# A change to a kernel

A Trainium2 kernel in Tile for eight cores. Each change is traced through the code before it is run; then its result is given, and at the end why.

## The inputs

From the reference program:

~~~python
kernel_name = 'mk_vit_tower_postln_d1_tok_img1024_r4_4dbc27'
~~~

The reference program's inputs, by name, type and shape, before any split over the cores:

~~~text
x: bfloat16 [8, 3, 256, 256]
L0_tok_scharr: bfloat16 [2, 1, 3, 3]
L0_attn_Wq: bfloat16 [256, 256]
L0_attn_bq: bfloat16 [256]
L0_attn_Wk: bfloat16 [256, 256]
L0_attn_bk: bfloat16 [256]
L0_attn_Wv: bfloat16 [256, 256]
L0_attn_bv: bfloat16 [256]
L0_ffn_Wr: bfloat16 [256, 8]
L0_ffn_W1: bfloat16 [8, 256, 1024]
L0_ffn_W2: bfloat16 [8, 1024, 256]
~~~

## The kernel

This version passes the check below.

~~~python
from concourse import mybir
import concourse.bass as bass
from concourse.libnrt import PhysicalAddress, get_dma_mask_from_physical, logical_to_physical_core_id
ALU = mybir.AluOpType
ACT = mybir.ActivationFunctionType
AX = mybir.AxisListType
ET = mybir.EngineType
F32, F16, BF16 = mybir.dt.float32, mybir.dt.float16, mybir.dt.bfloat16
U32, I32 = mybir.dt.uint32, mybir.dt.int32
GROUP = [list(range(8))]
CORES = ("core_a", "core_b", "hbm")
SW = (128, 64, 128)
S0 = (0, 128, 192)
NS = sum(SW)
CAP = 320
EPS = 1e-5
NEG = -1.0e30
EXT2 = 0x9C009C00
SL = [slice(0, 128), slice(128, 256)]
CLAMPED = "the values are clamped on the vector engine before they are stored"
def _gray_scale():
    import numpy as np
    w = np.array([0.2989, 0.587, 0.114])
    best = None
    for m in range(1024, 2048):
        beta = w[1] / m
        q = w / beta
        sh = np.array([2.0 ** max(0, int(np.floor(np.log2(2047 / v)))) for v in q])
        n = np.round(q * sh) / sh
        err = np.max(np.abs(n * beta / w - 1))
        if best is None or err < best[0]:
            best = (err, n, beta)
    return best[1], best[2]
GN, GB = _gray_scale()
def input_shard_spec():
    return {
        "x": (CORES, None, None, None),
        "L0_ffn_W1": (CORES, None, None),
        "L0_ffn_W2": (CORES, None, None),
    }
def kernel(tc, ins, outs):
    with tc.sbuf_pool(name="sb", bufs=1) as sb, tc.psum_pool(name="ps", bufs=1) as ps, \
            tc.manual_schedule(engines={ET.PE, ET.DVE, ET.Activation, ET.Pool}):
        _body(tc, tc.nc, ins, outs[0], sb, ps)
def _body(tc, nc, ins, out, sb, ps):
    x = ins["x"]
    v, s, g, pe = nc.vector, nc.scalar, nc.gpsimd, nc.tensor
    def T(name, shape, dt=F32):
        return sb.tile(shape, dt, name=name, tag=name)
    def bank(i, shape, name, dt=F32):
        return ps.tile(shape, dt, name=name, tag=f"bank{i}")
    xt = [T(f"xt{n}", [128, 3, 256], BF16) for n in range(2)]
    xv = x[0].rearrange("c (n p) w -> n p c w", p=128)
    ksc = T("ksc", [128, 18], BF16)
    nc.sync.dma_start(out=xt[0][:], in_=xv[0])
    nc.scalar.dma_start(out=ksc[:], in_=ins["L0_tok_scharr"].rearrange("a b c d -> (b a c d)").unsqueeze(0).broadcast_to((128, 18)))
    nc.sync.dma_start(out=xt[1][:], in_=xv[1])
    W = {k: T(k, [128, 2, 256], BF16) for k in ("Wq", "Wk", "Wv")}
    wr = T("wr", [128, 2, 8], BF16)
    bqc = T("bqc", [128, 2], BF16)
    bvc = T("bvc", [128, 2], BF16)
    nc.sync.dma_start(out=wr[:], in_=ins["L0_ffn_Wr"].rearrange("(k p) e -> p k e", p=128))
    for k in ("Wk", "Wq", "Wv"):
        nc.sync.dma_start(out=W[k][:], in_=ins["L0_attn_" + k].rearrange("(k p) d -> p k d", p=128))
    nc.sync.dma_start(out=bqc[:], in_=ins["L0_attn_bq"].rearrange("(k p) -> p k", p=128))
    nc.sync.dma_start(out=bvc[:], in_=ins["L0_attn_bv"].rearrange("(k p) -> p k", p=128))
    w1 = T("w1", [128, 2, 1024], BF16)
    nc.sync.dma_start(out=w1[:], in_=ins["L0_ffn_W1"][0].rearrange("(k p) f -> p k f", p=128))
    w2 = T("w2", [128, 8, 256], BF16)
    nc.sync.dma_start(out=w2[:], in_=ins["L0_ffn_W2"][0].rearrange("(k p) d -> p k d", p=128))
    ohs = T("ohs", [128, 2, 8], BF16)
    oha = T("oha", [128, 8, 2, 8], BF16)
    tb = [T(f"tb{i}", [128, 256], BF16) for i in range(2)]
    rows = [T(f"rows{i}", [128, 8, 256], BF16) for i in range(2)]
    eo = [T(f"eo{t}", [SW[t], 256], BF16) for t in range(3)]
    ea = [T(f"ea{t}", [128, 8, 256], BF16) for t in range(3)]
    ob = [T(f"ob{i}", [128, 256], BF16) for i in range(2)]
    oa = [T(f"oa{i}", [128, 8, 256], BF16) for i in range(2)]
    zz = T("zz", [128, 512], BF16)
    v.memset(zz[:], 0.0)
    dact = T("dact", [128, 1])
    g.memset(dact[:], 0.0)
    s.activation(dact[:], dact[:], ACT.Exp)
    wn = [0]
    def warm(n, b, cols=512):
        wn[0] += 1
        dum = bank(b, [128, 512], f"dum{wn[0]}")
        for _ in range(n):
            pe.matmul(dum[:, :cols], lhsT=zz[:, 0:128], rhs=zz[:, :cols], start=True, stop=True)
    dif = T("dif", [128, 130], F16)
    g.iota(dif[:], [[-1, 130]], base=2, channel_multiplier=1, allow_small_or_imprecise_dtypes=True)
    idif = T("idif", [128, 128], F16)
    g.iota(idif[:], [[-1, 128]], base=0, channel_multiplier=1, allow_small_or_imprecise_dtypes=True)
    G = [T(f"G{n}", [128, 258], F16) for n in range(2)]
    e8 = T("e8", [128, 128], I32)
    k16 = T("k16", [128, 1], I32)
    for n in range(2):
        g.memset(G[n][:, 0:1], 0.0)
        g.memset(G[n][:, 257:258], 0.0)
    for i in range(2):
        g.memset(oa[i][:].bitcast(U32), 0)
    dgr = T("dgr", [128, 3, 128], F16)
    for c in range(3):
        v.tensor_scalar(dgr[:, c, :], idif[:], 0.0, float(GN[c]), ALU.is_equal, ALU.mult)
    dm = T("dm", [128, 130], F16)
    v.tensor_scalar(dm[:], dif[:], 1.0, None, ALU.is_equal)
    id16 = T("id16", [128, 128], F16)
    v.tensor_scalar(id16[:], idif[:], 0.0, None, ALU.is_equal)
    idb = T("idb", [128, 128], BF16)
    v.tensor_scalar(idb[:], idif[:], 0.0, None, ALU.is_equal)
    negm = T("negm", [128, 128], BF16)
    v.tensor_scalar(negm[:], idif[:], 0.0, NEG, ALU.is_lt, ALU.mult)
    ones = T("ones", [128, 128], BF16)
    v.memset(ones[:], 1.0)
    uo = T("uo", [128, 128], F16)
    v.tensor_scalar(uo[:], idif[:], 0.0, -1.0, ALU.is_ge, ALU.mult)
    v.scalar_tensor_tensor(uo[:], id16[:], -1000.0, uo[:], ALU.mult, ALU.add)
    ustr = T("ustr", [128, 128], BF16)
    v.tensor_scalar(ustr[:], idif[:], 0.0, None, ALU.is_lt)
    ext = T("ext", [128, 2, 264], F16)
    v.memset(ext[:, :, 0:256].bitcast(U32), EXT2)
    kf = T("kf", [128, 18])
    v.tensor_copy(kf[:], ksc[:])
    B = T("B", [128, 3, 2, 130], F16)
    BP = [T(f"BP{k}", [128, 3, 2, 130], F16) for k in range(2)]
    kv = ksc[:].rearrange("p (o dy dx) -> p dy dx o", o=2, dy=3)
    for k, dy, pieces in ((0, 0, [slice(0, 3)]), (1, 2, [slice(d, d + 1) for d in range(3)])):
        for dxs in pieces:
            n = dxs.stop - dxs.start
            g.affine_select(BP[k][:, dxs], kv[:, dy, dxs].unsqueeze(3).broadcast_to((128, n, 2, 130)),
                            pattern=[[0, n], [0, 2], [-1, 130]], compare_op=ALU.is_equal, fill=0.0, base=2 - dy, channel_multiplier=1)
    for o in range(2):
        for dx in range(3):
            col = kf[:, o * 9 + 3 + dx:o * 9 + 4 + dx]
            if o == 1 and dx > 0:
                s.activation(B[:, dx, o, :], dm[:], ACT.Copy, scale=col)
            else:
                v.tensor_scalar(B[:, dx, o, :], dm[:], col, None, ALU.mult)
    g.iota(e8[:], [[-1, 128]], base=128, channel_multiplier=1)
    g.iota(k16[:], [[0, 1]], base=0, channel_multiplier=1)
    warm(5, 5)
    gp = [bank(0, [128, 256], "gp0"), bank(7, [128, 256], "gp1")]
    for n in range(2):
        for c in range(3):
            pe.matmul(gp[n][:], lhsT=dgr[:, c, :], rhs=xt[n][:, c, :], start=(c == 0), stop=(c == 2))
        s.activation(G[n][:, 1:257], gp[n][:], ACT.Copy, scale=0.5 * float(GB))
    v.tensor_tensor(B[:], B[:], BP[0][:], ALU.add)
    for k in range(2):
        v.tensor_scalar(ext[:, k, SL[k]], id16[:], -1.0 / 256, None, ALU.add)
    for dx in range(3):
        v.tensor_tensor(B[:, dx], B[:, dx], BP[1][:, dx], ALU.add)
    pid = v.partition_id()
    v.tensor_scalar(e8[:], e8[:], 7, None, ALU.bitwise_and)
    v.tensor_scalar(k16[:], k16[:], 8, None, ALU.bitwise_and)
    ei = T("ei", [128, 128], F16)
    v.tensor_scalar(ei[:], e8[:], 0.0, None, ALU.is_equal)
    tpre = T("tpre", [128, 128], BF16)
    v.scalar_tensor_tensor(tpre[:], idif[:], 0.0, ei[:], ALU.is_le, ALU.mult)
    tneg = T("tneg", [128, 2, 8], F16)
    sg = T("sg", [128, 2])
    v.tensor_scalar(sg[:, 1:2], k16[:], 8.0, None, ALU.is_ge)
    v.tensor_scalar(sg[:, 1:2], sg[:, 1:2], 2.0, -1.0, ALU.mult, ALU.add)
    v.scalar_tensor_tensor(sg[:, 0:1], idif[:, 0:1], 120.0, sg[:, 1:2], ALU.is_lt, ALU.mult)
    v.tensor_scalar(tneg[:, 0, :], ei[:, 0:8], sg[:, 0:1], None, ALU.mult)
    v.tensor_scalar(tneg[:, 1, :], ei[:, 0:8], sg[:, 1:2], -1.0, ALU.mult, ALU.mult)
    with tc.collective(replica_groups=GROUP, sems=8,
                       shared_outs=[oha[:]] + [b[:] for b in rows + oa] + [ea[t][:SW[t]] for t in range(3)]) as cc:
        sems = list(cc.sems)
        def bcast(dst, src, pat):
            sem = sems.pop(0)
            inc = cc.remote_dma_broadcast_einops(dst[:src.shape[0]], src[:], remote_sem=sem, repeat=pat)
            cc.wait_inc(sem, inc, acquire=[dst[:src.shape[0]]])
        bvf = T("bvf", [128, 2])
        g.tensor_copy(bvf[:], bvc[:])
        mps = bank(3, [128, 2, 256], "mps")
        M = T("M", [128, 2, 256], F16)
        cps = bank(6, [128, 32], "cps")
        csum = cps[:, 0:8]
        cq = T("cq", [128, 2])
        cb = T("cb", [128, 2, 128], F16)
        def m_mm(a):
            for k in range(2):
                pe.matmul(mps[:, a, :], lhsT=W["Wq"][:, k, SL[a]], rhs=W["Wk"][:, k, :], start=(k == 0), stop=(k == 1))
        def c_mm():
            for a in range(2):
                for k in range(2):
                    pe.matmul(cps[:, 8 + a:9 + a], lhsT=W["Wk"][:, k, SL[a]], rhs=bqc[:, k:k + 1], start=(k == 0), stop=(k == 1))
            for k in range(2):
                pe.matmul(csum, lhsT=ones[:], rhs=wr[:, k, :], start=(k == 0), stop=(k == 1))
            s.activation(cq[:], cps[:, 8:10], ACT.Copy, scale=1.0 / 16)
            for k in range(2):
                g.tensor_copy(cb[:, k, :], cq[:, k:k + 1].broadcast_to((128, 128)))
        hT = T("hT", [128, 2, 256], F16)
        hTb = T("hTb", [128, 2, 256], F16)
        cv = [[bank(i, [128, 2, 128], f"cv{i}") for i in p] for p in ((1, 2), (4, 5))]
        def conv(h):
            for d in range(2):
                for dx in range(3):
                    pe.matmul(cv[h][d][:], lhsT=G[h][:, d * 128 + dx: d * 128 + dx + 128],
                              rhs=B[:, dx, :, 1:129], start=(dx == 0), stop=False)
                for dx in range(3):
                    c, u = (127, 0) if h == 0 else (0, 129)
                    pe.matmul(cv[h][d][:, :, c:c + 1], lhsT=G[1 - h][:, d * 128 + dx: d * 128 + dx + 128],
                              rhs=B[:, dx, :, u:u + 1], start=False, stop=(dx == 2))
                with nc.allow_low_precision(reason="sum of two magnitudes, rounded once to fp16"):
                    v.tensor_reduce(hT[:, d, SL[h]], cv[h][d][:].rearrange("p o s -> p s o"),
                                    AX.X, ALU.add, apply_absolute_value=True)
        iota8 = T("iota8", [128, 8], U32)
        g.iota(iota8[:], [[1, 8]], base=0, channel_multiplier=0)
        iotas = T("iotas", [128, NS + 1], F16)
        g.iota(iotas[:], [[1, NS + 1]], base=-1001, channel_multiplier=0, allow_small_or_imprecise_dtypes=True)
        iotar = T("iotar", [128, NS + 1], F16)
        g.iota(iotar[:], [[-1, NS + 1]], base=NS - 1001, channel_multiplier=0, allow_small_or_imprecise_dtypes=True)
        cst = T("cst", [128, 8, 3])
        bnd = T("bnd", [128, 25])
        for t in range(3):
            g.iota(cst[:, :, t], [[384, 8]], base=S0[t] - 1536, channel_multiplier=1, allow_small_or_imprecise_dtypes=True)
            g.iota(bnd[:, 0:24].rearrange("p (e t) -> p e t", t=3)[:, :, t], [[384, 8]], base=S0[t] - 1536, channel_multiplier=0,
                   allow_small_or_imprecise_dtypes=True)
        g.memset(bnd[:, 24:25], 1536.0)
        cbase = T("cbase", [128, 2, 8])
        csign = T("csign", [128, 2, 8])
        for n in range(2):
            g.iota(cbase[:, n, :], [[384, 8]], base=-1536 + (CAP - 1) * n, channel_multiplier=0, allow_small_or_imprecise_dtypes=True)
            g.memset(csign[:, n, :], 1.0 - 2.0 * n)
        onesh = T("onesh", [128, 128], F16)
        g.memset(onesh[:], 1.0)
        rgi = T("rgi", [1, 18], I32)
        g.memset(rgi[:, 16:17], 1)
        g.memset(rgi[:, 17:18], -1)
        rgc = T("rgc", [1, 49], I32)
        g.memset(rgc[:, 0:1], 1)
        nhalf = T("nhalf", [128, 1])
        g.memset(nhalf[:], -0.5)
        ones16 = T("ones16", [128, 16])
        g.memset(ones16[:], 1.0)
        wvt = T("wvt", [128, 2, 264], F16)
        wvps = bank(3, [128, 2, 256], "wvps")
        gps = [[bank(b, [128, 128], f"gps{b}") for b in p] for p in ((0, 7), (1, 2))]
        GT = [T(f"GT{i}", [128, 2, 128], F16) for i in range(2)]
        V = [T(f"V{i}", [128, 264], F16) for i in range(2)]
        vps = [bank(3, [128, 264], "vps0"), bank(6, [128, 264], "vps1")]
        rps = [bank(1, [128, 264], "rps0"), bank(2, [128, 264], "rps1")]
        sp = [bank(0, [128, 128], "sp0"), bank(7, [128, 256], "sp1")]
        z = [bank(4, [128, 264], "z0"), bank(5, [128, 264], "z1")]
        pt = [[bank(0, [128, 128], "pt00")], [bank(7, [128, 128], "pt10"), bank(3, [128, 128], "pt11")]]
        R = [T(f"R{i}", [128, 264], F16) for i in range(2)]
        nm = [T(f"nm{i}", [128, 1]) for i in range(2)]
        P = [T(f"P{i}", [128, 128 * (i + 1)], F16) for i in range(2)]
        rs = [T(f"rs{i}", [128, 1]) for i in range(2)]
        dg = [T(f"dg{i}", [128, 128], F16) for i in range(2)]
        PT = [T(f"PT{i}", [128, i + 1, 128], F16) for i in range(2)]
        def w_mm():
            for a in range(2):
                for k in range(2):
                    pe.matmul(wvps[:, a, :], lhsT=W["Wv"][:, k, SL[a]], rhs=ext[:, k, 0:256], start=(k == 0), stop=(k == 1))
        def w_mm8():
            for a in range(2):
                for k in range(2):
                    pe.matmul(cps[:, 16 + 8 * a:24 + 8 * a], lhsT=W["Wv"][:, k, SL[a]], rhs=ext[:, k, 256:264], start=(k == 0), stop=(k == 1))
        def w_cp():
            s.copy(wvt[:, :, 0:256], wvps[:])
            s.copy(wvt[:, :, 256:264], cps[:, 16:32].rearrange("p (a e) -> p a e", a=2))
        def gt_mm(i):
            for a in range(2):
                for k in range(2):
                    pe.matmul(gps[i][a][:], lhsT=M[:, k, SL[a]], rhs=hT[:, k, SL[i]], start=(k == 0), stop=(k == 1))
        def gt_cp(i):
            s.copy(GT[i][:, 0, :], gps[i][0][:])
            v.tensor_copy(GT[i][:, 1, :], gps[i][1][:])
        def s_pre(i):
            n = 128 * (i + 1)
            for k in range(2):
                pe.matmul(sp[i][:], lhsT=cb[:, k, :], rhs=hT[:, k, :n], start=(k == 0), stop=False)
            pe.matmul(sp[i][:, SL[i]], lhsT=idb[:], rhs=negm[:], start=False, stop=False)
        def s_mm(i):
            for k in range(2):
                pe.matmul(sp[i][:], lhsT=GT[i][:, k, :], rhs=hT[:, k, :128 * (i + 1)], start=False, stop=(k == 1))
        def smax(i):
            v.tensor_reduce(nm[i][:], sp[i][:], AX.X, ALU.max, negate=True)
            s.activation(P[i][:], sp[i][:], ACT.Exp, bias=nm[i][:], accum_out=rs[i][:])
        def v_mm(i):
            for k in range(2):
                pe.matmul(vps[i][:], lhsT=hT[:, k, SL[i]], rhs=wvt[:, k, :], start=(k == 0), stop=(k == 1))
        def r_mm(i):
            for k in range(2):
                pe.matmul(rps[i][:], lhsT=hTb[:, k, SL[i]], rhs=ext[:, k, :], start=(k == 0), stop=(k == 1))
        def pt_mm(i):
            for k in range(i + 1):
                pe.matmul(pt[i][k][:], lhsT=P[i][:, SL[k]], rhs=id16[:], start=True, stop=True)
        def z_mm(i):
            pe.matmul(z[i][:], lhsT=dg[i][:], rhs=R[i][:], start=True, stop=False)
            for k in range(i + 1):
                pe.matmul(z[i][:], lhsT=PT[i][:, k, :], rhs=V[k][:], start=False, stop=(k == i))
        mx = [T(f"mx{i}", [128, 8]) for i in range(2)]
        ix = [T(f"ix{i}", [128, 8], U32) for i in range(2)]
        def route(i):
            v.max(mx[i][:], z[i][:, 256:264])
            v.max_index(ix[i][:], mx[i][:], z[i][:, 256:264])
            v.tensor_tensor(ohs[:, i, :], iota8[:], ix[i][:, 0:1].broadcast_to((128, 8)), ALU.is_equal)
        mv = [T(f"mv{i}", [128, 2]) for i in range(2)]
        ve = [T(f"ve{i}", [128, 1]) for i in range(2)]
        rstd = [T(f"rstd{i}", [128, 1]) for i in range(2)]
        nb = [T(f"nb{i}", [128, 1]) for i in range(2)]
        lr = [T(f"lr{i}", [128, 8]) for i in range(2)]
        z16 = [T(f"z16{i}", [128, 256], F16) for i in range(2)]
        lz = [bank(3, [128, 8], "lz0"), bank(6, [128, 8], "lz1")]
        def z_cols(o, i, cols):
            for k in range(i + 1):
                pe.matmul(o, lhsT=PT[i][:, k, :], rhs=V[k][:, cols], start=(k == 0), stop=False)
            pe.matmul(o, lhsT=dg[i][:], rhs=R[i][:, cols], start=False, stop=True)
        m_mm(0)
        m_mm(1)
        s.activation(M[:], mps[:], ACT.Copy, scale=1.0 / 16)
        conv(0)
        conv(1)
        c_mm()
        g.memset(ea[1][64:, :, :].bitcast(U32), 0)
        pid_g = g.partition_id()
        nmw = T("nmw", [128, 8])
        wh = [T(f"wh{q}", [128, 8, 128 >> q]) for q in range(3)]
        g.tensor_tensor(wh[0][:, 0:4], w2[:, 0:4, 0:128], w2[:, 0:4, 128:256], ALU.add)
        for k in range(2):
            v.scalar_tensor_tensor(ext[:, k, 256:264], csum, -1.0 / 256, wr[:, k, :], ALU.mult, ALU.add)
        for k in range(2):
            v.tensor_scalar(hTb[:, k, :], hT[:, k, :], bvf[:, k:k + 1], None, ALU.add)
        gt_mm(0)
        s.copy(GT[0][:, 0, :], gps[0][0][:])
        s.copy(GT[0][:, 1, :], gps[0][1][:])
        w_mm()
        gt_mm(1)
        v.tensor_copy(GT[1][:, 0, :], gps[1][0][:])
        s.copy(GT[1][:, 1, :], gps[1][1][:])
        w_mm8()
        w_cp()
        s_pre(0)
        s_pre(1)
        s_mm(0)
        smax(0)
        s_mm(1)
        v.tensor_reduce(nm[1][:], sp[1][:], AX.X, ALU.max, negate=True)
        v_mm(0)
        v_mm(1)
        r_mm(1)
        s.activation(P[1][:], sp[1][:], ACT.Exp, bias=nm[1][:], accum_out=rs[1][:])
        v.tensor_copy(V[0][:], vps[0][:])
        v.tensor_copy(V[1][:], vps[1][:])
        s.copy(R[1][:], rps[1][:])
        pt_mm(0)
        r_mm(0)
        g.tensor_scalar(dg[1][:], id16[:], rs[1][:], None, ALU.mult)
        g.tensor_tensor(wh[0][:, 4:8], w2[:, 4:8, 0:128], w2[:, 4:8, 128:256], ALU.add)
        pt_mm(1)
        v.tensor_copy(PT[1][:, 0, :], pt[1][0][:])
        s.copy(PT[1][:, 1, :], pt[1][1][:])
        s.copy(PT[0][:, 0, :], pt[0][0][:])
        v.tensor_scalar(dg[0][:], id16[:], rs[0][:], None, ALU.mult)
        s.copy(R[0][:], rps[0][:])
        z_cols(lz[1][:], 1, slice(256, 264))
        z_cols(lz[0][:], 0, slice(256, 264))
        z_cols(z[0][:, 0:256], 0, slice(0, 256))
        z_cols(z[1][:, 0:256], 1, slice(0, 256))
        s.copy(tb[0][:], z[0][:, 0:256])
        for i in (1, 0):
            v.max(mx[i][:], lz[i][:])
        for i in (1, 0):
            v.max_index(ix[i][:], mx[i][:], lz[i][:])
        for i in (1, 0):
            v.tensor_tensor(ohs[:, i, :], iota8[:], ix[i][:, 0:1].broadcast_to((128, 8)), ALU.is_equal)
        bcast(oha, ohs, "R p n f -> S p R n f")
        bcast(rows[0], tb[0], "R p f -> S p R f")
        s.copy(tb[1][:], z[1][:, 0:256])
        bcast(rows[1], tb[1], "R p f -> S p R f")
        st = [T(f"st{i}", [128, 6]) for i in range(2)]
        for i in range(2):
            v.tensor_copy(lr[i][:], lz[i][:])
        for i in range(2):
            v.bn_stats(st[i][:], z[i][:, 0:256])
        warm(4, 0)
        pid_pe = pe.partition_id()
        for q in range(2):
            n = 64 >> q
            g.tensor_tensor(wh[q + 1][:], wh[q][:, :, 0:n], wh[q][:, :, n:2 * n], ALU.add)
        ohf = oha[:].rearrange("p r n e -> p (r n) e")
        ohn = oha[:].rearrange("p r n e -> p n r e")
        ohq = oha[:].rearrange("p r n e -> p (r n e)")
        pq = bank(7, [128, 32], "pq")
        kt = bank(3, [128, 32], "kt")
        pp = bank(6, [128, 8, 16], "pp")
        cin = T("cin", [128, 2, 8], BF16)
        ct = T("ct", [128, 1], BF16)
        cmb = T("cmb", [128, 128], F16)
        pe.matmul(kt[:, 0:1], lhsT=ohq, rhs=ones[:, 0:1], start=True, stop=True)
        for n in range(2):
            v.tensor_tensor_scan(cin[:, n, :], ones16[:, 0:8], ohq[:, bass.ds(pid + 8 * n, 8, step=16)], 0.0, ALU.mult, ALU.add)
        pe.matmul(pq[:, 0:16].rearrange("p (n r o) -> p n r o", n=2, o=1), lhsT=uo[:], rhs=ohn[:, :, :, bass.ds(pid_pe, 1)], start=True, stop=False)
        v.tensor_copy(ct[:], kt[:, 0:1])
        pe.matmul(pq[:, 0:16], lhsT=ones[:], rhs=cin[:].rearrange("p n r -> p (n r)"), start=False, stop=True)
        pe.matmul(pq[:, 16:32], lhsT=ones[:], rhs=cin[:].rearrange("p n r -> p (n r)"), start=True, stop=True)
        pe.matmul(kt[:, 1:2], lhsT=tpre[:], rhs=ct[:], start=True, stop=True)
        sv = T("sv", [128, 16])
        rgf = T("rgf", [1, 16])
        lim = T("lim", [1, 2])
        sel = {}
        wd = [min(128 * (r + 1), NS) + 1 for r in range(8)] + [NS + 1] * 8
        def mksel(j):
            sel[j] = T(f"sel{j}", [128, wd[j]], BF16)
            v.tensor_scalar(sel[j][:], iotas[:, 0:wd[j]] if j < 8 else iotar[:], sv[:, j:j + 1], None, ALU.is_equal)
        v.tensor_copy(sv[:], pq[:, 0:16])
        v.tensor_scalar(cmb[:], onesh[:], kt[:, 1:2], float(CAP), ALU.mult, ALU.min)
        v.tensor_scalar(rgf[:], pq[0:1, 16:32], 1.0, 128.0, ALU.add, ALU.max)
        mksel(0)
        pe.matmul(kt[:, 24:26].unsqueeze(2), lhsT=cmb[:], rhs=tneg[:, :, bass.ds(pid_pe, 1)], start=True, stop=True)
        pe.matmul(kt[:, 8:24], lhsT=cmb[:], rhs=tneg[:].rearrange("p n e -> p (n e)"), start=True, stop=True)
        v.tensor_scalar(lim[:], kt[0:1, 24:26], NS + 1.0, None, ALU.add)
        mksel(1)
        for n in range(2):
            v.tensor_scalar(rgi[:, 8 * n:8 * n + 8], rgf[:, 8 * n:8 * n + 8], lim[:, 1 - n:2 - n], None, ALU.min)
        pe.matmul(pp[:].rearrange("p r m -> p (r m)"), lhsT=ustr[:], rhs=ohq, start=True, stop=False)
        ohr = oha[:].rearrange("p r n e -> p r (n e)")
        for r in range(7):
            pe.matmul(pp[:, r + 1:, :], lhsT=ones[:], rhs=ohr[:, r:r + 1, :].broadcast_to((128, 7 - r, 16)), start=False, stop=(r == 6))
        pc = T("pc", [128, 16])
        ge = T("ge", [128, 16])
        code = T("code", [128, 2])
        drop = T("drop", [128, 2])
        fac = T("fac", [128, 2])
        dcode = T("dcode", [128, 2, 128], F16)
        gb = T("gb", [128, 2, 25], BF16)
        nt = T("nt", [128, 16])
        pps = T("pps", [128, 8, 16])
        own = pps[:].rearrange("p r m -> p (r m)")[:, bass.ds(pid_g * 16, 16)]
        ohl = ohs[:].rearrange("p n e -> p (n e)")
        cbf = cbase[:].rearrange("p n e -> p (n e)")
        s.copy(nt[:], kt[:, 8:24])
        s.copy(pps[:], pp[:])
        g.tensor_tensor(ge[:], own, nt[:], ALU.add)
        g.tensor_scalar(ge[:], ge[:], 0.0, 10000.0, ALU.is_ge, ALU.mult)
        g.tensor_tensor(pc[:], own, csign[:].rearrange("p n e -> p (n e)"), ALU.mult)
        g.tensor_tensor(pc[:], pc[:], cbf, ALU.add)
        g.tensor_tensor(pc[:], pc[:], ge[:], ALU.add)
        g.tensor_tensor(pc[:], pc[:], ohl, ALU.mult)
        g.tensor_tensor(ge[:], ge[:], ohl, ALU.mult)
        einT = T("einT", [128, 2, NS], BF16)
        ep = [bank(1 + d, [128, 512], f"ep{d}") for d in range(2)]
        for d in range(2):
            pe.matmul(ep[d][:], lhsT=zz[:, 0:128], rhs=zz[:, 0:512], start=True, stop=True)
        for j in range(2, 13):
            mksel(j)
        sd = {}
        for step in range(4):
            if step < 3:
                j = 13 + step
                sd[step] = T(f"sd{j}", [128, NS + 1], F16)
                s.activation(sd[step][:], iotar[:], ACT.Abs, bias=sv[:, j:j + 1], scale=-1.0)
            if step > 0:
                j = 12 + step
                sel[j] = T(f"sel{j}", [128, NS + 1], BF16)
                s.activation(sel[j][:], sd[step - 1][:], ACT.Relu, bias=1.0, scale=-1.0)
        sregs = [pe.shape_register(i) for i in range(32)]
        def load_vals(ap, n, lo_val, hi_val):
            _, vals = nc.values_load_multi_w_load_instructions(
                ap, engines=[ET.PE], min_val=lo_val, max_val=hi_val, skip_runtime_bounds_check_because=CLAMPED)
            return vals[:n]
        def move_regs(vals, first, step=None):
            for q in range(0, len(vals), 4):
                pe.move_shape(sregs[first + q:first + q + 4], [[(one if step is None else step, x)] + [(one, one)] * 3 for x in vals[q:q + 4]])
        vals = load_vals(rgi[:], 18, -1, NS + 1)
        one = vals[16]
        move_regs(vals[0:8], 0)
        move_regs(vals[8:16], 8, vals[17])
        for j in range(16):
            for d in range(2):
                o, r = (ep[d][:, 0:wd[j]], sel[j][:]) if j < 8 else (ep[d][:, NS + 1:0:-1], sel[j][:, NS::-1])
                pe.matmul(o.shape_from_register(sregs[j]), lhsT=rows[j // 8][:, j % 8, SL[d]],
                          rhs=r.shape_from_register(sregs[j]), start=False, stop=False, skip_group_check=True)
        v.tensor_copy(einT[:, 0, 0:128], ep[0][:, 1:129])
        s.copy(einT[:, 1, 0:128], ep[1][:, 1:129])
        v.tensor_copy(einT[:, 0, 128:NS], ep[0][:, 129:NS + 1])
        s.copy(einT[:, 1, 128:NS], ep[1][:, 129:NS + 1])
        v.tensor_reduce(nmw[:], wh[2][:], AX.X, ALU.add)
        s.activation(nmw[:], nmw[:], ACT.Copy, scale=-1.0 / 256)
        v.tensor_reduce(code[:], pc[:].rearrange("p (n e) -> p n e", n=2), AX.X, ALU.add)
        for i in range(2):
            v.tensor_scalar(dcode[:, i, :], id16[:], code[:, i:i + 1], None, ALU.mult)
        v.tensor_tensor(gb[:], code[:].unsqueeze(2).broadcast_to((128, 2, 25)), bnd[:].unsqueeze(1).broadcast_to((128, 2, 25)), ALU.is_ge)
        crow = bank(7, [128, 512], "crow")
        def fill(n):
            for _ in range(n):
                pe.matmul(crow[:, 256:512], lhsT=zz[:, 0:128], rhs=zz[:, 0:256], start=True, stop=True)
        fill(2)
        grow = bank(6, [128, 2, 25], "grow")
        cr = T("cr", [128, 256], F16)
        g25 = T("g25", [1, 2, 25])
        c24 = T("c24", [1, 2, 24])
        hf = [T(f"hf{t}", [128, 8, SW[t]], BF16) for t in range(3)]
        hpb = [0]
        def ffn1(t):
            for q in range(2):
                hp = bank((0, 3, 6)[hpb[0] % 3], [128, 4, SW[t]], f"hp{t}{q}")
                hpb[0] += 1
                for f4 in range(4):
                    f = 4 * q + f4
                    for d in range(2):
                        pe.matmul(hp[:, f4, :], lhsT=w1[:, d, f * 128:(f + 1) * 128], rhs=einT[:, d, S0[t]:S0[t] + SW[t]], start=(d == 0), stop=(d == 1))
                s.activation(hf[t][:, 4 * q:4 * q + 4, :], hp[:], ACT.Relu)
        def ffn2(t):
            op = bank((4, 5, 4)[t], [128, 256], f"op{t}")
            for f in range(8):
                pe.matmul(op[:SW[t], :], lhsT=hf[t][:, f, :], rhs=w2c[:, f, :], start=(f == 0), stop=(f == 7))
            s.copy(eo[t][:], op[:SW[t], :])
            bcast(ea[t], eo[t], "R p f -> S p R f")
        ffn1(0)
        for i in range(2):
            pe.matmul(crow[:, SL[i]], lhsT=ones[:], rhs=dcode[:, i, :], start=True, stop=True)
        pe.matmul(grow[:], lhsT=ones[:], rhs=gb[:], start=True, stop=True)
        w2c = T("w2c", [128, 8, 256], BF16)
        for f in range(8):
            v.tensor_scalar(w2c[:, f, :], w2[:, f, :], nmw[:, f:f + 1], None, ALU.add)
        v.tensor_copy(cr[:], crow[:, 0:256])
        v.tensor_copy(g25[:], grow[0:1])
        for i in range(2):
            v.bn_aggr(mv[i][:], st[i][:])
        for i in range(2):
            v.tensor_scalar(ve[i][:], rs[i][:], rs[i][:], EPS, ALU.mult, ALU.mult)
        v.tensor_reduce(drop[:], ge[:].rearrange("p (n e) -> p n e", n=2), AX.X, ALU.add)
        for i in range(2):
            v.tensor_tensor(ve[i][:], ve[i][:], mv[i][:, 1:2], ALU.add)
        g.tensor_tensor(c24[:], g25[:, :, 0:24], g25[:, :, 1:25], ALU.subtract)
        g.tensor_scalar(c24[:], c24[:], 256.0, 256.0, ALU.mult, ALU.min)
        g.tensor_scalar(rgc[:, 1:49].rearrange("p (t i e) -> p i e t", i=2, e=8), c24[:].rearrange("p i (e t) -> p i e t", t=3), 1.0, None, ALU.max)
        g.tensor_scalar(fac[:], drop[:], 0.0016, 16.0, ALU.mult, ALU.add)
        for i in range(2):
            g.tensor_tensor(rstd[i][:], ve[i][:], nhalf[:], ALU.pow)
        ffn1(1)
        for i in range(2):
            s.activation(z16[i][:], z[i][:, 0:256], ACT.Copy, scale=1.0 / 16)
        selt = {}
        def mkselt(t):
            for e in range(8):
                if t == 0 and e == 4:
                    for i in range(2):
                        v.tensor_scalar(nb[i][:], mx[i][:, 0:1], rstd[i][:], -1.0, ALU.mult, ALU.mult)
                q = T(f"st_{e}_{t}", [128, 256], BF16)
                v.tensor_scalar(q[:], cr[:], cst[:, e, t:t + 1], None, ALU.is_equal)
                selt[e, t] = q
        mkselt(0)
        mkselt(1)
        ffn2(0)
        ffn1(2)
        es = [T(f"es{i}", [128, 1]) for i in range(2)]
        for i in range(2):
            ex = T(f"ex{i}", [128, 8])
            s.activation(ex[:], lr[i][:], ACT.Exp, bias=nb[i][:], scale=rstd[i][:], accum_out=es[i][:])
        ffn2(1)
        vals = load_vals(rgc[:, 0:17], 17, 1, 256)
        one = vals[0]
        move_regs(vals[1:17], 0)
        dgs = [T(f"dgs{i}", [128, 128], F16) for i in range(2)]
        ve2 = [T(f"ve2{i}", [128, 1]) for i in range(2)]
        mkselt(2)
        for i in range(2):
            g.tensor_scalar(dgs[i][:], id16[:], es[i][:], fac[:, i:i + 1], ALU.mult, ALU.mult)
        ffn2(2)
        for i in range(2):
            g.tensor_scalar(ve2[i][:], ve[i][:], es[i][:], es[i][:], ALU.mult, ALU.mult)
            g.tensor_scalar(ve2[i][:], ve2[i][:], EPS, None, ALU.mult)
        s.activation(dact[:], ones16[:, 0:1], ACT.Abs_reciprocal_sqrt)
        yp = [bank(1 + i, [128, 256], f"yp{i}") for i in range(2)]
        def comb(i, t, es_=range(8)):
            for e in es_:
                reg = sregs[16 * (t % 2) + 8 * i + e]
                o, r, first = yp[i][:], ea[t][:, e, :], t == 0 and e == 0
                if not first:
                    o, r = o.shape_from_register(reg), r.shape_from_register(reg)
                pe.matmul(o, lhsT=selt[e, t][:, SL[i]], rhs=r, start=first, stop=first, skip_group_check=not first)
            if t == 1:
                pe.matmul(yp[i][:], lhsT=dgs[i][:], rhs=z16[i][:], start=False, stop=False, skip_group_check=True)
        comb(0, 0)
        comb(1, 0)
        vals = load_vals(rgc[:, 17:49], 32, 1, 256)
        move_regs(vals[0:16], 16)
        comb(0, 1)
        comb(1, 1)
        move_regs(vals[16:32], 0)
        comb(0, 2)
        comb(1, 2)
        zr = [T(f"zr{i}", [128, 1]) for i in range(2)]
        osem = [sems.pop(0) for _ in range(2)]
        for i in range(2):
            sq = T(f"sq{i}", [128, 256], BF16)
            ss = T(f"ss{i}", [128, 1])
            s.activation(sq[:], yp[i][:], ACT.Square, accum_out=ss[:])
            s.activation(zr[i][:], ss[:], ACT.Abs_reciprocal_sqrt, bias=ve2[i][:], scale=1.0 / 256)
            s.activation(ob[i][:], yp[i][:], ACT.Copy, scale=zr[i][:])
        for arm in tc.SwitchCoreId([ET.Pool], n=128):
            me = arm.logical % 8
            phys = [logical_to_physical_core_id(arm.logical - me + r, arm.node_id_4) for r in range(8)]
            masks = [get_dma_mask_from_physical(p, phys[0]) for p in phys]
            pa = PhysicalAddress.from_phys(phys[0], node_id=arm.node_id_4)
            for i in range(2):
                cc.remote_dma(oa[i][:, me, :], ob[i][:], remote_sem=osem[i], pid=pa.pnc, routing_id=pa.rid, dma_engine_mask=masks[me])
            if me == 0:
                for i in range(2):
                    cc.wait_inc(osem[i], sum(bin(m).count("1") for m in masks), acquire=[oa[i][:]])
    ov = out.rearrange("b (n p) f -> n p b f", p=128)
    for i in range(2):
        nc.sync.dma_start(out=ov[i], in_=oa[i][:])
~~~

## The check

Each version is built for the chip and then run in the instruction-level simulator with its race detector on. The run must end, and the outputs must be finite and agree with the reference within bounds. A version can fail by a data race, a semaphore race, a deadlock, NaN or inf, wrong values, a read of memory that it has not written, or a refusal by the build. The simulator fills memory that was never written with NaN and refuses most reads of bytes that still belong to an earlier tile. Tile gives a tile its slot at its first write; tiles of one tag take their slots in the order in which the code first writes them, while other ready work may be reordered; a deadlock over slots is found when the kernel is built.

## Change 1, to the kernel above

~~~diff
--- before.py
+++ after.py
@@ -94,6 +94,7 @@
     G = [T(f"G{n}", [128, 258], F16) for n in range(2)]
     e8 = T("e8", [128, 128], I32)
     k16 = T("k16", [128, 1], I32)
+    g.iota(e8[:], [[-1, 128]], base=128, channel_multiplier=1)
     for n in range(2):
         g.memset(G[n][:, 0:1], 0.0)
         g.memset(G[n][:, 257:258], 0.0)
@@ -112,11 +113,10 @@
     v.tensor_scalar(negm[:], idif[:], 0.0, NEG, ALU.is_lt, ALU.mult)
     ones = T("ones", [128, 128], BF16)
     v.memset(ones[:], 1.0)
-    uo = T("uo", [128, 128], F16)
-    v.tensor_scalar(uo[:], idif[:], 0.0, -1.0, ALU.is_ge, ALU.mult)
-    v.scalar_tensor_tensor(uo[:], id16[:], -1000.0, uo[:], ALU.mult, ALU.add)
-    ustr = T("ustr", [128, 128], BF16)
-    v.tensor_scalar(ustr[:], idif[:], 0.0, None, ALU.is_lt)
+    v.tensor_scalar(k16[:], e8[:, 0:1], 8, None, ALU.bitwise_and)
+    v.tensor_scalar(e8[:], e8[:], 7, None, ALU.bitwise_and)
+    ei = T("ei", [128, 128], F16)
+    v.tensor_scalar(ei[:], e8[:], 0.0, None, ALU.is_equal)
     ext = T("ext", [128, 2, 264], F16)
     v.memset(ext[:, :, 0:256].bitcast(U32), EXT2)
     kf = T("kf", [128, 18])
@@ -136,8 +136,6 @@
                 s.activation(B[:, dx, o, :], dm[:], ACT.Copy, scale=col)
             else:
                 v.tensor_scalar(B[:, dx, o, :], dm[:], col, None, ALU.mult)
-    g.iota(e8[:], [[-1, 128]], base=128, channel_multiplier=1)
-    g.iota(k16[:], [[0, 1]], base=0, channel_multiplier=1)
     warm(5, 5)
     gp = [bank(0, [128, 256], "gp0"), bank(7, [128, 256], "gp1")]
     for n in range(2):
@@ -150,19 +148,6 @@
     for dx in range(3):
         v.tensor_tensor(B[:, dx], B[:, dx], BP[1][:, dx], ALU.add)
     pid = v.partition_id()
-    v.tensor_scalar(e8[:], e8[:], 7, None, ALU.bitwise_and)
-    v.tensor_scalar(k16[:], k16[:], 8, None, ALU.bitwise_and)
-    ei = T("ei", [128, 128], F16)
-    v.tensor_scalar(ei[:], e8[:], 0.0, None, ALU.is_equal)
-    tpre = T("tpre", [128, 128], BF16)
-    v.scalar_tensor_tensor(tpre[:], idif[:], 0.0, ei[:], ALU.is_le, ALU.mult)
-    tneg = T("tneg", [128, 2, 8], F16)
-    sg = T("sg", [128, 2])
-    v.tensor_scalar(sg[:, 1:2], k16[:], 8.0, None, ALU.is_ge)
-    v.tensor_scalar(sg[:, 1:2], sg[:, 1:2], 2.0, -1.0, ALU.mult, ALU.add)
-    v.scalar_tensor_tensor(sg[:, 0:1], idif[:, 0:1], 120.0, sg[:, 1:2], ALU.is_lt, ALU.mult)
-    v.tensor_scalar(tneg[:, 0, :], ei[:, 0:8], sg[:, 0:1], None, ALU.mult)
-    v.tensor_scalar(tneg[:, 1, :], ei[:, 0:8], sg[:, 1:2], -1.0, ALU.mult, ALU.mult)
     with tc.collective(replica_groups=GROUP, sems=8,
                        shared_outs=[oha[:]] + [b[:] for b in rows + oa] + [ea[t][:SW[t]] for t in range(3)]) as cc:
         sems = list(cc.sems)
@@ -298,7 +283,6 @@
             v.max(mx[i][:], z[i][:, 256:264])
             v.max_index(ix[i][:], mx[i][:], z[i][:, 256:264])
             v.tensor_tensor(ohs[:, i, :], iota8[:], ix[i][:, 0:1].broadcast_to((128, 8)), ALU.is_equal)
-        mv = [T(f"mv{i}", [128, 2]) for i in range(2)]
         ve = [T(f"ve{i}", [128, 1]) for i in range(2)]
         rstd = [T(f"rstd{i}", [128, 1]) for i in range(2)]
         nb = [T(f"nb{i}", [128, 1]) for i in range(2)]
@@ -315,10 +299,17 @@
         conv(0)
         conv(1)
         c_mm()
-        g.memset(ea[1][64:, :, :].bitcast(U32), 0)
         pid_g = g.partition_id()
+        tneg = T("tneg", [128, 2, 8], F16)
+        sg = T("sg", [128, 2])
+        g.tensor_scalar(sg[:, 1:2], k16[:], 0.25, -1.0, ALU.mult, ALU.add)
+        g.tensor_scalar(sg[:, 0:1], idif[:, 0:1], 120.0, sg[:, 1:2], ALU.is_lt, ALU.mult)
+        g.tensor_scalar(tneg[:, 0, :], ei[:, 0:8], sg[:, 0:1], None, ALU.mult)
+        g.tensor_scalar(tneg[:, 1, :], ei[:, 0:8], sg[:, 1:2], -1.0, ALU.mult, ALU.mult)
+        limc = T("limc", [128, 2], F16)
+        g.memset(limc[:], (NS + 1) / 128)
         nmw = T("nmw", [128, 8])
-        wh = [T(f"wh{q}", [128, 8, 128 >> q]) for q in range(3)]
+        wh = [T(f"wh{q}", [128, 8, 128 >> q], F16) for q in range(3)]
         g.tensor_tensor(wh[0][:, 0:4], w2[:, 0:4, 0:128], w2[:, 0:4, 128:256], ALU.add)
         for k in range(2):
             v.scalar_tensor_tensor(ext[:, k, 256:264], csum, -1.0 / 256, wr[:, k, :], ALU.mult, ALU.add)
@@ -331,6 +322,12 @@
         gt_mm(1)
         v.tensor_copy(GT[1][:, 0, :], gps[1][0][:])
         s.copy(GT[1][:, 1, :], gps[1][1][:])
+        uo = T("uo", [128, 128], F16)
+        v.tensor_scalar(uo[:], idif[:], 0.0, -1.0, ALU.is_ge, ALU.mult)
+        ustr = T("ustr", [128, 128], BF16)
+        v.tensor_scalar(ustr[:], idif[:], 0.0, None, ALU.is_lt)
+        tpre = T("tpre", [128, 128], BF16)
+        v.scalar_tensor_tensor(tpre[:], idif[:], 0.0, ei[:], ALU.is_le, ALU.mult)
         w_mm8()
         w_cp()
         s_pre(0)
@@ -355,6 +352,7 @@
         s.copy(PT[1][:, 1, :], pt[1][1][:])
         s.copy(PT[0][:, 0, :], pt[0][0][:])
         v.tensor_scalar(dg[0][:], id16[:], rs[0][:], None, ALU.mult)
+        v.scalar_tensor_tensor(uo[:], id16[:], -1000.0, uo[:], ALU.mult, ALU.add)
         s.copy(R[0][:], rps[0][:])
         z_cols(lz[1][:], 1, slice(256, 264))
         z_cols(lz[0][:], 0, slice(256, 264))
@@ -371,16 +369,20 @@
         bcast(rows[0], tb[0], "R p f -> S p R f")
         s.copy(tb[1][:], z[1][:, 0:256])
         bcast(rows[1], tb[1], "R p f -> S p R f")
-        st = [T(f"st{i}", [128, 6]) for i in range(2)]
+        ssz = [T(f"ssz{i}", [128, 1]) for i in range(2)]
+        for i in range(2):
+            sqz = T(f"sqz{i}", [128, 256], BF16)
+            s.activation(sqz[:], z[i][:, 0:256], ACT.Square, accum_out=ssz[i][:])
         for i in range(2):
             v.tensor_copy(lr[i][:], lz[i][:])
-        for i in range(2):
-            v.bn_stats(st[i][:], z[i][:, 0:256])
+        with nc.allow_low_precision(reason="partial sums of a mean over 256 weights"):
+            for q in range(2):
+                n = 64 >> q
+                v.tensor_tensor(wh[q + 1][:], wh[q][:, :, 0:n], wh[q][:, :, n:2 * n], ALU.add)
         warm(4, 0)
         pid_pe = pe.partition_id()
-        for q in range(2):
-            n = 64 >> q
-            g.tensor_tensor(wh[q + 1][:], wh[q][:, :, 0:n], wh[q][:, :, n:2 * n], ALU.add)
+        v.tensor_reduce(nmw[:], wh[2][:], AX.X, ALU.add)
+        s.activation(nmw[:], nmw[:], ACT.Copy, scale=-1.0 / 256)
         ohf = oha[:].rearrange("p r n e -> p (r n) e")
         ohn = oha[:].rearrange("p r n e -> p n r e")
         ohq = oha[:].rearrange("p r n e -> p (r n e)")
@@ -390,32 +392,31 @@
         cin = T("cin", [128, 2, 8], BF16)
         ct = T("ct", [128, 1], BF16)
         cmb = T("cmb", [128, 128], F16)
-        pe.matmul(kt[:, 0:1], lhsT=ohq, rhs=ones[:, 0:1], start=True, stop=True)
         for n in range(2):
             v.tensor_tensor_scan(cin[:, n, :], ones16[:, 0:8], ohq[:, bass.ds(pid + 8 * n, 8, step=16)], 0.0, ALU.mult, ALU.add)
         pe.matmul(pq[:, 0:16].rearrange("p (n r o) -> p n r o", n=2, o=1), lhsT=uo[:], rhs=ohn[:, :, :, bass.ds(pid_pe, 1)], start=True, stop=False)
+        pe.matmul(kt[:, 0:1], lhsT=ohq, rhs=ones[:, 0:1], start=True, stop=True)
         v.tensor_copy(ct[:], kt[:, 0:1])
         pe.matmul(pq[:, 0:16], lhsT=ones[:], rhs=cin[:].rearrange("p n r -> p (n r)"), start=False, stop=True)
         pe.matmul(pq[:, 16:32], lhsT=ones[:], rhs=cin[:].rearrange("p n r -> p (n r)"), start=True, stop=True)
         pe.matmul(kt[:, 1:2], lhsT=tpre[:], rhs=ct[:], start=True, stop=True)
         sv = T("sv", [128, 16])
         rgf = T("rgf", [1, 16])
-        lim = T("lim", [1, 2])
         sel = {}
-        wd = [min(128 * (r + 1), NS) + 1 for r in range(8)] + [NS + 1] * 8
+        wd = [min(128 * (r + 1), NS) + 1 for r in range(8)] * 2
         def mksel(j):
             sel[j] = T(f"sel{j}", [128, wd[j]], BF16)
-            v.tensor_scalar(sel[j][:], iotas[:, 0:wd[j]] if j < 8 else iotar[:], sv[:, j:j + 1], None, ALU.is_equal)
+            v.tensor_scalar(sel[j][:], iotas[:, 0:wd[j]] if j < 8 else iotar[:, NS + 1 - wd[j]:], sv[:, j:j + 1], None, ALU.is_equal)
         v.tensor_copy(sv[:], pq[:, 0:16])
         v.tensor_scalar(cmb[:], onesh[:], kt[:, 1:2], float(CAP), ALU.mult, ALU.min)
-        v.tensor_scalar(rgf[:], pq[0:1, 16:32], 1.0, 128.0, ALU.add, ALU.max)
+        v.tensor_scalar(rgf[:], pq[0:1, 16:32], 1.0, 64.0, ALU.add, ALU.max)
+        pe.matmul(kt[:, 24:26], lhsT=onesh[:], rhs=limc[:], start=True, stop=False)
+        pe.matmul(kt[:, 24:26].unsqueeze(2), lhsT=cmb[:], rhs=tneg[:, :, bass.ds(pid_pe, 1)], start=False, stop=True)
+        pe.matmul(kt[:, 8:24], lhsT=cmb[:], rhs=tneg[:].rearrange("p n e -> p (n e)"), start=True, stop=True)
         mksel(0)
-        pe.matmul(kt[:, 24:26].unsqueeze(2), lhsT=cmb[:], rhs=tneg[:, :, bass.ds(pid_pe, 1)], start=True, stop=True)
-        pe.matmul(kt[:, 8:24], lhsT=cmb[:], rhs=tneg[:].rearrange("p n e -> p (n e)"), start=True, stop=True)
-        v.tensor_scalar(lim[:], kt[0:1, 24:26], NS + 1.0, None, ALU.add)
+        v.tensor_tensor(rgi[:, 0:16].rearrange("p (n r) -> p n r", n=2), rgf[:].rearrange("p (n r) -> p n r", n=2),
+                        kt[0:1, 25:23:-1].unsqueeze(2).broadcast_to((1, 2, 8)), ALU.min)
         mksel(1)
-        for n in range(2):
-            v.tensor_scalar(rgi[:, 8 * n:8 * n + 8], rgf[:, 8 * n:8 * n + 8], lim[:, 1 - n:2 - n], None, ALU.min)
         pe.matmul(pp[:].rearrange("p r m -> p (r m)"), lhsT=ustr[:], rhs=ohq, start=True, stop=False)
         ohr = oha[:].rearrange("p r n e -> p r (n e)")
         for r in range(7):
@@ -432,8 +433,23 @@
         own = pps[:].rearrange("p r m -> p (r m)")[:, bass.ds(pid_g * 16, 16)]
         ohl = ohs[:].rearrange("p n e -> p (n e)")
         cbf = cbase[:].rearrange("p n e -> p (n e)")
+        sd = {}
+        def asel1(j):
+            sd[j] = T(f"sd{j}", [128, wd[j]], F16)
+            s.activation(sd[j][:], iotar[:, NS + 1 - wd[j]:], ACT.Abs, bias=sv[:, j:j + 1], scale=-1.0)
+        def asel2(j):
+            sel[j] = T(f"sel{j}", [128, wd[j]], BF16)
+            s.activation(sel[j][:], sd[j][:], ACT.Relu, bias=1.0, scale=-1.0)
+        asel1(8)
         s.copy(nt[:], kt[:, 8:24])
+        asel2(8)
         s.copy(pps[:], pp[:])
+        asel1(9)
+        asel1(10)
+        asel2(9)
+        asel1(11)
+        asel2(10)
+        asel2(11)
         g.tensor_tensor(ge[:], own, nt[:], ALU.add)
         g.tensor_scalar(ge[:], ge[:], 0.0, 10000.0, ALU.is_ge, ALU.mult)
         g.tensor_tensor(pc[:], own, csign[:].rearrange("p n e -> p (n e)"), ALU.mult)
@@ -445,18 +461,9 @@
         ep = [bank(1 + d, [128, 512], f"ep{d}") for d in range(2)]
         for d in range(2):
             pe.matmul(ep[d][:], lhsT=zz[:, 0:128], rhs=zz[:, 0:512], start=True, stop=True)
-        for j in range(2, 13):
+        for j in [*range(2, 8), *range(12, 16)]:
             mksel(j)
-        sd = {}
-        for step in range(4):
-            if step < 3:
-                j = 13 + step
-                sd[step] = T(f"sd{j}", [128, NS + 1], F16)
-                s.activation(sd[step][:], iotar[:], ACT.Abs, bias=sv[:, j:j + 1], scale=-1.0)
-            if step > 0:
-                j = 12 + step
-                sel[j] = T(f"sel{j}", [128, NS + 1], BF16)
-                s.activation(sel[j][:], sd[step - 1][:], ACT.Relu, bias=1.0, scale=-1.0)
+        g.memset(ea[1][64:, :, :].bitcast(U32), 0)
         sregs = [pe.shape_register(i) for i in range(32)]
         def load_vals(ap, n, lo_val, hi_val):
             _, vals = nc.values_load_multi_w_load_instructions(
@@ -468,18 +475,17 @@
         vals = load_vals(rgi[:], 18, -1, NS + 1)
         one = vals[16]
         move_regs(vals[0:8], 0)
-        move_regs(vals[8:16], 8, vals[17])
         for j in range(16):
+            if j == 4:
+                move_regs(vals[8:16], 8, vals[17])
             for d in range(2):
-                o, r = (ep[d][:, 0:wd[j]], sel[j][:]) if j < 8 else (ep[d][:, NS + 1:0:-1], sel[j][:, NS::-1])
+                o, r = (ep[d][:, 0:wd[j]], sel[j][:]) if j < 8 else (ep[d][:, NS + 1:NS + 1 - wd[j]:-1], sel[j][:, ::-1])
                 pe.matmul(o.shape_from_register(sregs[j]), lhsT=rows[j // 8][:, j % 8, SL[d]],
                           rhs=r.shape_from_register(sregs[j]), start=False, stop=False, skip_group_check=True)
         v.tensor_copy(einT[:, 0, 0:128], ep[0][:, 1:129])
         s.copy(einT[:, 1, 0:128], ep[1][:, 1:129])
         v.tensor_copy(einT[:, 0, 128:NS], ep[0][:, 129:NS + 1])
         s.copy(einT[:, 1, 128:NS], ep[1][:, 129:NS + 1])
-        v.tensor_reduce(nmw[:], wh[2][:], AX.X, ALU.add)
-        s.activation(nmw[:], nmw[:], ACT.Copy, scale=-1.0 / 256)
         v.tensor_reduce(code[:], pc[:].rearrange("p (n e) -> p n e", n=2), AX.X, ALU.add)
         for i in range(2):
             v.tensor_scalar(dcode[:, i, :], id16[:], code[:, i:i + 1], None, ALU.mult)
@@ -505,7 +511,7 @@
                         pe.matmul(hp[:, f4, :], lhsT=w1[:, d, f * 128:(f + 1) * 128], rhs=einT[:, d, S0[t]:S0[t] + SW[t]], start=(d == 0), stop=(d == 1))
                 s.activation(hf[t][:, 4 * q:4 * q + 4, :], hp[:], ACT.Relu)
         def ffn2(t):
-            op = bank((4, 5, 4)[t], [128, 256], f"op{t}")
+            op = bank((2, 4, 5)[t], [128, 256], f"op{t}")
             for f in range(8):
                 pe.matmul(op[:SW[t], :], lhsT=hf[t][:, f, :], rhs=w2c[:, f, :], start=(f == 0), stop=(f == 7))
             s.copy(eo[t][:], op[:SW[t], :])
@@ -520,12 +526,10 @@
         v.tensor_copy(cr[:], crow[:, 0:256])
         v.tensor_copy(g25[:], grow[0:1])
         for i in range(2):
-            v.bn_aggr(mv[i][:], st[i][:])
-        for i in range(2):
             v.tensor_scalar(ve[i][:], rs[i][:], rs[i][:], EPS, ALU.mult, ALU.mult)
         v.tensor_reduce(drop[:], ge[:].rearrange("p (n e) -> p n e", n=2), AX.X, ALU.add)
         for i in range(2):
-            v.tensor_tensor(ve[i][:], ve[i][:], mv[i][:, 1:2], ALU.add)
+            v.scalar_tensor_tensor(ve[i][:], ssz[i][:], 1.0 / 256, ve[i][:], ALU.mult, ALU.add)
         g.tensor_tensor(c24[:], g25[:, :, 0:24], g25[:, :, 1:25], ALU.subtract)
         g.tensor_scalar(c24[:], c24[:], 256.0, 256.0, ALU.mult, ALU.min)
         g.tensor_scalar(rgc[:, 1:49].rearrange("p (t i e) -> p i e t", i=2, e=8), c24[:].rearrange("p i (e t) -> p i e t", t=3), 1.0, None, ALU.max)
@@ -533,8 +537,6 @@
         for i in range(2):
             g.tensor_tensor(rstd[i][:], ve[i][:], nhalf[:], ALU.pow)
         ffn1(1)
-        for i in range(2):
-            s.activation(z16[i][:], z[i][:, 0:256], ACT.Copy, scale=1.0 / 16)
         selt = {}
         def mkselt(t):
             for e in range(8):
@@ -548,6 +550,8 @@
         mkselt(1)
         ffn2(0)
         ffn1(2)
+        for i in range(2):
+            s.activation(z16[i][:], z[i][:, 0:256], ACT.Copy, scale=1.0 / 16)
         es = [T(f"es{i}", [128, 1]) for i in range(2)]
         for i in range(2):
             ex = T(f"ex{i}", [128, 8])
~~~

### Trace

1. The hunks in order:
 - `e8` iota moves up the Pool queue.
 - `k16` becomes `e8[:, 0:1] & 8`; `ei` moves up; `uo`, `ustr`, `tpre` move down.
 - The old iotas and the block building `tpre`, `sg`, `tneg` go; `mv` goes.
 - `sg`, `tneg` are built on Pool; new `limc`; `wh` becomes F16; the `ea[1]` memset leaves its place.
 - `uo` is finished after `dg[0]`.
 - `bn_stats` is replaced by ACT Square into `ssz`; `wh[1]`, `wh[2]` move to DVE; `nmw` moves up.
 - `kt[:, 0:1]` matmul moves; `lim` is folded into PSUM; `wd` is `[...] * 2`; floor 128 becomes 64.
 - sel 8..11 come from ACT, 12..15 from DVE; the `ea[1]` memset lands here.
 - sregs 8..15 are set at `j == 4`.
 - op banks go (4,5,4) to (2,4,5); `ve` uses `ssz`; `z16` moves after `ffn1(2)`.

2. Constants. `e8[p, 0]` = 128 + p, and 128 has bit 3 clear, so `& 8` gives p & 8, as the old `k16` did. `k16` is read from `e8` before the in-place `& 7`, and Tile orders that write after the read. `sg[:,1]` = `k16*0.25 - 1` gives -1 for 0 and +1 for 8; the old form `(k16>=8)*2-1` gives the same. `sg[:,0]` multiplies by `idif[:,0:1] < 120`, as before. All operands are SBUF, so Pool's lack of access to PSUM does not bar them. `tneg` is unchanged in value.

3. Moved definitions. Is each name written before its first reader? `uo` has both writes before the `pq` matmul, `tpre` before `kt[:, 1:2]`, `ustr` before `pp`, `ei` before `tneg` and `tpre`. `id16`, used by the second `uo` line, is written at the top. Entry on the diagonal is -1 - 1000 = -1001, exact in F16. Removed names `lim`, `mv`, `st` have no remaining reader: `bn_aggr`, `mv[i][:, 1:2]` and `lim[:, 1-n:2-n]` are all deleted.

4. Folded limit. 321/128 = 2.5078125 needs nine significant bits, so F16 holds it; `onesh` times `limc` sums to 321. The first matmul starts `kt[:, 24:26]`, the next has `start=False` over the same two columns, so it adds. The Trainium skill's PSUM page says a start clears the bits of the whole bank: does one fall in between? The following line in order is the accumulating matmul, and `kt[:, 8:24]` starts only after it stops. The earlier columns 0 and 1 keep their data, since only bits are cleared. The sum is 321 + kt, as `lim` was.

5. `kt[0:1, 25:23:-1]` lists columns 25 then 24, so n=0 gets column 25, which was `lim[:, 1:2]`. Correct. One PSUM input and one SBUF input on DVE is legal, and `rgi[:, 0:16]` I32 was a DVE output before. `nt` on ACT reads the same bank as the DVE min. Tile serialises same-bank pairs of engines within a tensor, so no collision follows.

6. Sel widths. `wd` = 129, 257, 321, ... twice. `iotar[c]` = -681 - c, so its last 129 columns, c = 192..320, hold -873..-1001. Reversed by `sel[:, ::-1]`, element k holds -1001 + k. A selected token has sv = (exclusive count) - 1000, so k = count + 1. For j = 8 the count runs within n=1 over rank 0 alone, because the scan uses `bass.ds(pid + 8 * n, 8, step=16)` per n; k is at most 128, inside 129. For j = 9 at most 256 inside 257. For j = 15, width 321, the old case; larger k drops out.

7. Output for j = 8: `ep[d][:, 321:192:-1]` is columns 321..193, 129 of them; element k goes to 321 - k, the old mapping. For j = 15, `321:0:-1` is the old slice. Register counts: max(total + 1, 64) is at most max(129, 64) = 129 for rank 0 and 128(r+1)+1 later, so no count passes `wd[j]`; for ranks 2 and up the limit of 321 binds. Could the smaller floor drop a token? The last token is at k = total, and the count is total + 1 or more, so none is cut except by the limit, as before. The `zz` start matmuls write all 512 columns of both `ep` banks, so unvisited columns hold zero.

8. Coverage of `sel`: 0 and 1 by `mksel`, 2..7 and 12..15 by the list, 8..11 by `asel1`/`asel2`. That is 16. On ACT, |sv - iotar| is zero on a match and an integer of at least 1 elsewhere; Relu(1 - d) gives 1 or 0. Values reach about 2025, exact in F16. ACT reads `sv` after DVE writes it, and `sd[j]` precedes `sel[j]` for every j in the printed order.

9. sregs 8..15 are moved at `j == 4`, before their first use at j = 8; sregs 0..7 are untouched then. `one` is still `vals[16]`, and `vals` is not reassigned before that line.

10. Variance replaced by mean square: is z centred? `ext` is identity minus 1/256 (0x9C00 is -2^-8), and both R and V pass through it, so each z row sums to rounding size. Mean square equals variance closely. `ssz` is fp32 by `accum_out`; `ve` = ssz/256 + rs²·EPS. Same quantity.

11. `wh` F16: the sums of bf16 weights lose about 2^-11 relative, which vanishes in a mean over 256. `wh[1]`, `wh[2]` sit inside `allow_low_precision`; `wh[0]` is a Pool elementwise add. A refusal there? F16 `tensor_tensor` adds on `B` already stand without that context, so the elementwise form is accepted at least on DVE. `nmw` is done before `w2c` reads it.

12. PSUM banks. `op0` takes bank 2 after `ep1`, whose last readers, the `einT` copies, precede it and feed it through `ffn1(0)`. `yp1` takes bank 2 after `s.copy(eo[0])`. `op1` takes bank 4 from z0 and `op2` bank 5 from z1; last reads of z are the `z16` copies, printed before `ffn2(1)`. Cycle? ACT order is eo0, relu of `ffn1(2)`, `z16`, `ex`, eo1. PE order is `ffn2(0)`, `ffn1(2)`, `ffn2(1)`. `ffn2(1)` waits for `z16`, which waits only for earlier PE work. `ex` waits for `nb` and `rstd`, fed by `ssz` and `ve`, all earlier. No cycle.

13. `ea[1][64:]` memset now comes after the first broadcasts. Peers write only `dst[:src.shape[0]]`, that is partitions 0..63, so an early remote write shares no byte with it. `comb(0, 1)` reads all 128 partitions after it, a dependency Tile tracks. `zz` and `ep` are not involved.

14. Other order changes. `kt[:, 0:1]` now follows the opening `pq` matmul, but `kt` is bank 3 and `pq` bank 7, so the open group keeps its bits. Bank 3 was `lz0`, whose last reader `lr` stays before. DVE's `wh` adds wait on Pool's `wh[0][:, 4:8]`, which waits on `rs[1]`, earlier work. SBUF: `wh` falls by 3584 bytes per partition and `sel` shrinks; `sqz` adds 1024 and `sd` little, so no growth.

15. Nothing failed. The riskiest new access is the reversed narrow `ep[d][:, NS + 1:NS + 1 - wd[j]:-1]` with a register count; `max(total + 1, 64)` against `wd[j]` and the per-n scan close it. Next is the moved `z16` read of banks 4 and 5, closed by `(2, 4, 5)[t]`. The residual doubt is a builder rule on the F16 adds or reversed slices. The forecast is a pass.

Verdict before the run: it passes the check (chance of passing: 84 in 100).

### Result

The version passed the check.

## Why change 1 passed

A near version deadlocked:

~~~text
concourse.bass_interp.DeadlockException: Deadlock detected!
Tile op0_769 (needed by I-770, InstMatmult from kernel.py::510) is waiting for a slot of tag 'bank4' of pool 'ps' (bufs=1); all of that tag's slots are held by z0_266.
If the tiles on a line above must be live at the same time, raise bufs= for their tag or give some of them another tag.
Core 0, ins I-771, InstMatmult from kernel.py::510 deadlocked waiting for instruction I-770, InstMatmult from kernel.py::510 to start in instruction I-771
Core 0, ins I-772, InstMatmult from kernel.py::510 deadlocked waiting for instruction I-771, InstMatmult from kernel.py::510 to start in instruction I-772
[cut]
~~~

From that version to this one (the hunks that bear on the fault; 12 others are left out):

~~~diff
--- before.py
+++ after.py
@@ -506,5 +512,5 @@
                 s.activation(hf[t][:, 4 * q:4 * q + 4, :], hp[:], ACT.Relu)
         def ffn2(t):
-            op = bank((4, 5, 4)[t], [128, 256], f"op{t}")
+            op = bank((2, 4, 5)[t], [128, 256], f"op{t}")
             for f in range(8):
                 pe.matmul(op[:SW[t], :], lhsT=hf[t][:, f, :], rhs=w2c[:, f, :], start=(f == 0), stop=(f == 7))
~~~

The easiest place to break was the PSUM slot of the first output tile. `z[0]` and `z[1]` hold banks 4 and 5 until their last reads, the `z16` copies, which change 1 prints after `ffn1(2)`. ACT is in `tc.manual_schedule(engines=...)`, and in ACT's printed order those copies follow `s.copy(eo[0][:], op[:SW[0], :])` of `ffn2(0)`.

The near version kept `bank((4, 5, 4)[t], ...)`; its `z16` lines are not printed, but no shown hunk touches them and z0 still holds its slot, so the late `z16` is taken to be the same. There `op0` needs bank 4 and waits for z0. z0 is freed only after `z16[0]`, and that copy sits on ACT behind the `eo[0]` copy, which reads `op0`. The message names both ends: `op0_769` waits for a slot of `bank4`, held by `z0_266`. I-771 and I-772 merely wait in line behind I-770. That `bufs=1` gives one slot per tag comes from the code and the message.

`bank((2, 4, 5)[t], ...)` opens the cycle. Bank 2 was `ep1`, last read by the `einT[:, 1, ...]` copies, which ACT's printed order puts before the relus of `ffn1(0)` that `ffn2(0)` needs. `op1` and `op2` take banks 4 and 5 in `ffn2(1)` and `ffn2(2)`, both printed after `z16`. `yp1` reuses bank 2 only after the `eo[0]` copy. The near diff changes much else, but the message names this slot.

On a chip. No chip run of this version is shown, and a pass in the simulator leaves that open.

The trace in hindsight. The forecast was right. Step 12 decided it: it walked banks 2, 4 and 5 through `ep1`, z0, z1, the three op tiles and `yp1`, and ordered ACT as eo0, relu, `z16`, `ex`, eo1. Step 15 ranked the reversed narrow `ep` slice above this; the near run shows the bank choice as the trap, which step 15 put second.

Two steps hold a false detail that leaves their conclusions standing. Step 12 says the last readers of `ep1` feed `op0` through `ffn1(0)`. `ffn1(0)` reads only `einT` columns 0..127, so the last copy, `einT[:, 1, 128:NS]`, does not feed it; ACT's order puts that copy before `op0`. Step 8 says the Abs values reach about 2025. That is a bound over eight ranks; ACT now builds only j = 8..11, ranks 0..3, where `sv` is at most 512 and the values stay within 1513. Recounted: `iotar` columns 192..320 hold -873..-1001, `321:192:-1` gives 129 columns and the `wh` saving is 3584 bytes.

The open doubt of steps 11 and 15, a builder rule on F16 adds or reversed slices, rested on a guess about the builder; the pass settles it for the check.

To carry over. When the last read of a one-slot PSUM tile moves later in an engine's printed order, check that no tile wanting that bank must first be written, by any engine, and then read by that same engine before that read.
